# A change to a kernel

A Trainium2 kernel in raw Bass. Each change is traced through the code before it is run; then its result is given, and at the end why.

## The inputs

From the reference program:

~~~python
kernel_name = 'mk_early_fusion_d2_tok_img256_r4_e532ba'
~~~

The reference program's inputs, by name, type and shape:

~~~text
x: float32 [4, 64, 128, 64]
txt: float32 [4, 77, 64]
L0_tok_W: float32 [64, 1152]
L0_attn_Wq: float32 [64, 64]
L0_attn_bq: float32 [64]
L0_attn_Wk: float32 [64, 64]
L0_attn_bk: float32 [64]
L0_attn_Wv: float32 [64, 64]
L0_attn_bv: float32 [64]
L0_attn_Wg: float32 [64, 192]
L0_attn_bg: float32 [192]
L0_attn_input_bias: float32 [64]
L0_attn_norm_scale: float32 [64]
L0_ffn_Wr: float32 [64, 8]
L0_ffn_br: float32 [8]
L0_ffn_W1: float32 [8, 64, 64]
L0_ffn_b1: float32 [8, 64]
L0_ffn_g1: float32 [8, 64]
L0_ffn_be1: float32 [8, 64]
L0_ffn_m1: float32 [8, 64]
L0_ffn_v1: float32 [8, 64]
L0_ffn_W2: float32 [8, 64, 64]
L0_ffn_b2: float32 [8, 64]
L0_ffn_g2: float32 [8, 64]
L0_ffn_be2: float32 [8, 64]
L0_ffn_m2: float32 [8, 64]
L0_ffn_v2: float32 [8, 64]
L0_ffn_Wo: float32 [8, 64, 64]
L0_ffn_bo: float32 [8, 64]
L1_attn_W_in: float32 [256, 64]
L1_attn_conv_w: float32 [128, 4]
L1_attn_conv_b: float32 [128]
L1_attn_W_xproj: float32 [80, 128]
L1_attn_W_dt: float32 [128, 16]
L1_attn_b_dt: float32 [128]
L1_attn_A_log: float32 [128, 32]
L1_attn_D: float32 [128]
L1_attn_W_out: float32 [64, 128]
L1_attn_W_ff1: float32 [32, 64]
L1_attn_b_ff1: float32 [32]
L1_attn_W_ff2: float32 [64, 32]
L1_attn_b_ff2: float32 [64]
L1_ffn_attention_mask: float32 [8, 1, 1, 1024]
L1_ffn_wr: float32 [64, 1]
L1_ffn_br: float32 [1]
L1_ffn_w1: float32 [64, 256]
L1_ffn_b1: float32 [256]
L1_ffn_w2: float32 [256, 64]
L1_ffn_b2: float32 [64]
~~~

## The kernel

This version passes the check below. Parts that the changes do not touch are left out, as marked.

~~~python
import math
from contextlib import ExitStack
import numpy as np
import concourse.bass as bass
from concourse import mybir
F32 = mybir.dt.float32
BF16 = mybir.dt.bfloat16
ALU = mybir.AluOpType
ACT = mybir.ActivationFunctionType
AX_X = mybir.AxisListType.X
B, C, T, V = 4, 64, 128, 64
D = 64
PATCH, STRIDE, PAD = 16, 8, 8
NP_ = (T + PAD - PATCH) // STRIDE + 1
NF = PATCH // 2 + 1
assert PATCH == 2 * STRIDE and T == NP_ * STRIDE
RH = STRIDE // 2
TXT = 77
TOK = V * NP_
S = TOK + TXT
NPAIR = B // 2
L = 16
NC = -(-S // L)
SP = NC * L
NG = 3
G = SP // NG
CG = NC // NG
HC = 64 // L
E = 8
DI, DS, DTR, KC = 128, 32, 16, 4
NPS = 4
NS = DS // (2 * NPS)
NSEG = B * NG
HM = 32
HF = 256
KEEP = max(1, int(0.5 * S)) - 1
NT = -(-S // 128)
LAST = S - 128 * (NT - 1)
LASTP = SP - 128 * (NT - 1)
RMS_SCALE = 2.0 ** -30
EDGE = 2.0 ** -7
assert G <= 512 and NC % NG == 0 and SP == NG * G
OG = 7
NOG = -(-D // OG)
WEIGHTS = [("Wq", 128), ("Wk", 128), ("Wv", 128), ("Wi", 128), ("Wf", 128), ("Wo", 128), ("Wr", E), ("ebias", 128),
           ("Win", 4 * DI), ("XB", 128), ("XC", 128), ("XD", 128), ("WdtT", DI), ("WoutT", 2 * 128), ("FF1", 128),
           ("FF2", 128), ("wr", 2 * 128), ("w1", 2 * HF), ("w2", 2 * D), ("ident", 128), ("ones", 128),
           ("cmask", HC), ("hmask", 2), ("eyes", DS), ("eyes8", E), ("after", 128), ("order", NT), ("b2row", D), ("brow", E), ("A_log", DS),
           ("conv_w", KC), ("cols", 16)]
EXPERTS = [("E1", E * 128), ("E2", E * 128), ("E3", E * 128)]
COLS = ["bq", "bk", "bv", "bi", "bf", "bo", "ib", "ns", "br", "conv_b", "b_dt", "Dm", "ff1b", "ff2b", "b1a", "b1b"]
BN = ["b1", "b2", "g1", "g2", "be1", "be2", "m1", "m2", "v1", "v2"]
def places(sizes):
    at, out = 0, {}
    for name, n in sizes:
        out[name] = (at, n)
        at += n
    return out, at
def build(nc, x, txt, wdft, wts, wexp, bn, out, dbg=None):
    lay, nw = places(WEIGHTS)
    elay, ne = places(EXPERTS)
    with ExitStack() as ctx:
        def sb(name, shape, dt=F32):
            return ctx.enter_context(nc.sbuf_tensor(name, shape, dt))
        sems = {}
        def s(name):
            if name not in sems:
                sems[name] = ctx.enter_context(nc.semaphore(name))
            return sems[name]
        PS = ctx.enter_context(nc.psum_tensor("PS", [128, 8, 512], F32))
        W_ = sb("weights", [128, nw])
        def w(name):
            a, n = lay[name]
            return W_[:, a:a + n]
        def col(name):
            a = lay["cols"][0] + COLS.index(name)
            return W_[:, a:a + 1]
        H = sb("hidden", [128, NPAIR, SP])
        pool_ = sb("pair_arrays", [128, 10, NPAIR, SP])
        P1, P2, P3, P4, P5, P6, P7, P8, P9, P10 = (pool_[:, i] for i in range(10))
        big = sb("big", [128, 2 * NPAIR * D * NC])
        Wt = sb("token_weights", [128, PATCH * 128])
        bnw = sb("bn_params", [128, len(BN), E])
# ... lines 84 to 96 left out
        dram_decay = nc.dram_tensor("decay_rows", [NPAIR, 2, D * NC], F32, kind="Internal").ap()
# ... lines 98 to 104 left out
        WV = [P4, P8]
        ve, dfw, hr = P1, P5, P6
        DBC = big[:, 0:NPAIR * D * NC].rearrange("p (a n) -> p a n", a=NPAIR)
        UM = big[:, NPAIR * D * NC:].rearrange("p (a n) -> p a n", a=NPAIR)
        UMc = big[:, NPAIR * D * NC:].rearrange("p (a i c) -> p a i c", a=NPAIR, i=D)
        lagmem = big[:, NPAIR * D * NC:]
        prod = [lagmem[:, i * SP:(i + 1) * SP] for i in range(4)]
        term = [lagmem[:, (4 + i) * SP:(5 + i) * SP] for i in range(2)]
        rows_t = [Wt[:, i * 256:(i + 1) * 256] for i in range(2)]
        spread = [Wt[:, 512 + i * 256:768 + i * 256] for i in range(4)]
        khalf = [Wt[:, 1536 + i * 256:1792 + i * 256].rearrange("p (b h j) -> p b h j", b=2, h=2) for i in range(2)]
        qdiag = [a.rearrange("p a t -> p (a t)").rearrange("p (c b r) -> p c b r", b=2, r=L) for a in (P8, P10)]
        INTER_BANKS = (4, 5, 0, 1, 2, 3)
        CB = 512 // (2 * L)
        IB = -(-(NC - 1) // CB)
        NL = NPAIR * L
        EW = big[:, 0:ne]
        def ew(name, e):
            a = elay[name][0] + e * 128
            return EW[:, a:a + 128]
        def twin(a, i):
            return a.rearrange("p a t -> p (a t)")[:, i * NPAIR * G:(i + 1) * NPAIR * G].rearrange("p (a t) -> p a t", a=NPAIR)
# ... lines 127 to 131 left out
        part_bf = [gate[:, 1024 + i * 64:1024 + i * 64 + NT * E // 2].bitcast(BF16).rearrange("p (j e) -> p j e", e=E)
                   for i in range(2)]
        wTb = P5[:, 1, 0:SP // 2].bitcast(BF16)
        wT = P5[:, 0, :]
        pick8 = big[:, ne:ne + E * 64].bitcast(BF16)
        tstart = [min(128 * j, SP - 128) for j in range(NT)]
        def batch_array(i, b):
            return big[:, (4 * i + b) * SP:(4 * i + b + 1) * SP]
        assert 16 * SP <= 2 * NPAIR * D * NC
        SBC = pool_[:, 3:5].rearrange("p s a t -> p s (a t)").bitcast(BF16)
        def bc(b):
            return SBC[:, :, b * SP:(b + 1) * SP]
        pick = Wt[:, :].bitcast(BF16)
        diagD = sb("D_diagonal", [128, 128])
# ... lines 146 to 148 left out
        dlo = [dlo_sb[:, i, :] for i in range(2)]
        resid = [P6, P7]
        expo, frelu, logs = (P8, P9), (P1, P10), (P2, P3)
        def pair_of(i, p):
            return big[:, (4 * i + 2 * p) * SP:(4 * i + 2 * p + 2) * SP].rearrange("q (b t) -> q b t", b=2)
        ring_mem = [pool_[:, a:b].rearrange("p s a t -> p (s a t)") for a, b in ((5, 9), (0, 3))]
        def ring(mem, i):
            n = 2 * NPS * G
            return [ring_mem[mem][:, i * n:(i + 1) * n].rearrange("p (c h t) -> p c h t", c=NPS, h=2)[:, c] for c in range(NPS)]
        hbuf, hcbuf, cbuf, decays, bx = ring(0, 0), ring(0, 1), ring(0, 2), ring(1, 0), ring(1, 1)
        B_BANKS = (2, 6)
        carry = sb("scan_carry", [128, DS])
        def at(i, seg):
            return big[:, 4 * i * SP + seg * G:4 * i * SP + (seg + 1) * G]
        TOK_BANKS = ((0, 1, 2), (3, 6, 7), (4, 5, 6), (7, 0, 1))
        wrow = [(P5, P6)[b // 2][:, b % 2] for b in range(B)]
        hid = [P7, P8, P9, P10]
        RES = big[:, 0:B * NT * D].rearrange("p (b j d) -> p b j d", b=B, j=NT)
        beats = [big[:, 4096 + i * 640:4096 + i * 640 + SP // 2].bitcast(BF16) for i in range(3)]
        later = Wt[:, 0:SP]
        ROWS = [(128, [(b, 4 * i + j) for j in range(4)]) for b in range(B) for i in range(2)] + \
               [(LAST, [(b, NT - 1) for b in range(B)])]
        RANK_BANKS = (3, 6)
        RESID = [(p, j, nj, n) for p in range(NPAIR) for j, nj, n in ((0, 4, 128), (4, 4, 128), (NT - 1, 1, LAST))]
        groups = [(p, k) for p in range(NPAIR) for k in range(NG)]
        NGR = len(groups)
        def cols(k):
            return slice(k * G, (k + 1) * G)
        def half(b):
            return slice(64 * (b % 2), 64 * (b % 2) + 64)
        def block_pieces(b, h):
            b0, b1, b2 = TOK_BANKS[b]
            return [(b0, 1, 0, 7), (b1, 0, 7, 8), (b2, 0, 15, 1)] if h else [(b0, 0, 0, 8), (b1, 0, 8, 8)]
        def chunks(a):
            return a.rearrange("p (c r) -> p c r", r=L)
        def stepper(eng, name):
            n = [0]
            def step(ins):
                n[0] += 1
                ins.then_inc(s(name), 1)
                eng.wait_ge(s(name), n[0])
            return step
        def seq_of(e):
            return e * 128, min(128, SP - e * 128)
        def ln_mean(pe, n, g):
            p, k = groups[g]
            if g >= 2:
                pe.wait_ge(s("ln_centred"), NGR * (n - 1) + g - 1)
            nc.tensor.matmul(PS[:, g % 2, 0:G], w("ones"), H[:, p, cols(k)], start=True, stop=True).then_inc(s("ln_mean"), 1)
        def ln_var(pe, n, g, sq):
            p, k = groups[g]
            pe.wait_ge(s("ln_sq"), NGR * (n - 1) + g + 1)
            if g >= 2:
                pe.wait_ge(s("ln_ln"), NGR * (n - 1) + g - 1)
            nc.tensor.matmul(PS[:, 2 + g % 2, 0:G], w("ones"), sq[:, p, cols(k)], start=True, stop=True).then_inc(s("ln_var"), 1)
        def ln_square(act, n, g, xc, sq):
            p, k = groups[g]
            act.wait_ge(s("ln_centred"), NGR * (n - 1) + g + 1)
            nc.scalar.activation(sq[:, p, cols(k)], xc[:, p, cols(k)], ACT.Square).then_inc(s("ln_sq"), 1)
        def ln_log(act, n, g, rs):
            p, k = groups[g]
            act.wait_ge(s("ln_var"), NGR * (n - 1) + g + 1)
            nc.scalar.activation(rs[:, p, cols(k)], PS[:, 2 + g % 2, 0:G], ACT.Ln, bias=EPS5, scale=1.0 / D).then_inc(s("ln_ln"), 1)
        def ln_root(act, n, gs, rs):
            act.wait_ge(s("ln_ln"), NGR * (n - 1) + gs[-1] + 1)
            for g in gs:
                p, k = groups[g]
                nc.scalar.activation(rs[:, p, cols(k)], rs[:, p, cols(k)], ACT.Exp, scale=-0.5).then_inc(s("ln_rs"), 1)
        def ln_centre(dve, n, g, xc):
            p, k = groups[g]
            dve.wait_ge(s("ln_mean"), NGR * (n - 1) + g + 1)
            nc.vector.scalar_tensor_tensor(xc[:, p, cols(k)], PS[:, g % 2, 0:G], -1.0 / D, H[:, p, cols(k)],
                                           ALU.mult, ALU.add).then_inc(s("ln_centred"), 1)
        def ln_scale(dve, n, g, xc, rs):
            p, k = groups[g]
            dve.wait_ge(s("ln_rs"), NGR * (n - 1) + g + 1)
            nc.vector.tensor_tensor(xc[:, p, cols(k)], xc[:, p, cols(k)], rs[:, p, cols(k)], ALU.mult).then_inc(s("ln_out"), 1)
        def ln_pe(pe, n, ready, sq):
            for g in range(NGR + 1):
                if g < NGR:
                    ready(g)
                    ln_mean(pe, n, g)
                if g >= 1:
                    ln_var(pe, n, g - 1, sq)
        def ln_act(act, n, xc, sq, rs):
            for g in range(NGR + 1):
                if g < NGR:
                    ln_square(act, n, g, xc, sq)
                if g >= 1:
                    ln_log(act, n, g - 1, rs)
            ln_root(act, n, range(NGR), rs)
        def ln_dve(dve, n, xc, rs):
            for g in range(NGR):
                ln_centre(dve, n, g, xc)
            for g in range(NGR):
                ln_scale(dve, n, g, xc, rs)
        block = ctx.enter_context(nc.Block())
        @block.sync
        def _(sp):
            sp.dma_start(P1.rearrange("p a t -> p (a t)")[:, 0:NOG * 128 + OG * PATCH], wdft).then_inc(s("w_dft_in"), 16)
            xv = x.rearrange("b c (m h r) v -> b h c m (r v)", h=2, r=RH)
            for b in range(B):
                for hh in range(2):
                    sp.dma_start(xs[half(hh), b, 0:NP_].rearrange("c m r v -> c m (r v)"), xv[b, hh]).then_inc(s(f"x_in{b}"), 16)
                if b == 0:
                    sp.dma_start(W_[:, :], wts).then_inc(s("w_in"), 16)
                    sp.dma_start(txt_sb[:, :].rearrange("t (b d) -> t b d", b=B),
                                 txt.rearrange("b t d -> t b d")).then_inc(s("txt_in"), 16)
            sp.dma_start(bnw[:, :, :].rearrange("p a b -> p (a b)"), bn).then_inc(s("bn_in"), 16)
            sp.wait_ge(s("dend_ready"), 1)
            for p in range(NPAIR):
# ... lines 260 to 267 left out
            sp.wait_ge(s("states"), NPAIR)
            sp.dma_start(EW, wexp).then_inc(s("experts_in"), 16)
            for x_, (n, members) in enumerate(ROWS):
                b, j = members[0]
# ... lines 272 to 279 left out
        def _(pe):
# ... lines 281 to 286 left out
            def tokens_pe(b):
                pe.wait_ge(s(f"x_in{b}"), 32)
                for i, (m0, nm) in enumerate(((0, 8), (8, 8), (NP_, 1))):
                    if nm == 1:
                        pe.wait_ge(s("x_pad"), b + 1)
                    for q in range(RH):
                        last = nc.tensor.matmul(PS[:, TOK_BANKS[b][i], 0:nm * V], Wtok[:, q].rearrange("p h o -> p (h o)"),
                                                xs[:, b, m0:m0 + nm, q, :], start=(q == 0), stop=(q == RH - 1))
                last.then_inc(s("tok_ps"), 1)
# ... lines 296 to 353 left out
            def turn(u):
                p, (t0, n) = u // NT, seq_of(u % NT)
                if u >= 2:
                    pe.wait_ge(s("rows_ev"), u - 1)
                nc.tensor.transpose(PS[0:n, 6 + u % 2, 0:128], ve[:, p, t0:t0 + n], w("ident"))
                nc.tensor.transpose(PS[0:n, 6 + u % 2, 128:256], k_[:, p, t0:t0 + n], w("ident")).then_inc(s("rows_ps"), 1)
            def chunks_of(x_):
                i = x_ % IB
                return range(1 + i * CB, min(1 + (i + 1) * CB, NC))
# ... lines 363 to 406 left out
            def ready2(g):
                pe.wait_ge(s("mlstm_out"), g + 1)
# ... lines 409 to 422 left out
            NX = NG * E
            def layer1(n):
                if n >= 1:
                    pe.wait_ge(s("h1_ev"), n)
                for p in range(NPAIR):
                    last = nc.tensor.matmul(PS[:, 2 + p, 0:G], ew("E1", n % E), P1[:, p, cols(n // E)],
                                            start=True, stop=True)
                last.then_inc(s("l1_ps"), 1)
            def layer2(n):
                pe.wait_ge(s("h1_ev"), n + 1)
                if n >= 1:
                    pe.wait_ge(s("h2_ev"), n)
                for p in range(NPAIR):
                    last = nc.tensor.matmul(PS[:, 4 + p, 0:G], ew("E2", n % E), twin(h1b, n % 2)[:, p, :],
                                            start=True, stop=True)
                last.then_inc(s("l2_ps"), 1)
            def spread_weight(n):
                if n >= 2:
                    pe.wait_ge(s("hw_ready"), n - 1)
                nc.tensor.matmul(PS[:, 6 + n % 2, 0:G], pick8[:, (n % E) * 128:(n % E + 1) * 128], wTb[:, cols(n // E)],
                                 start=True, stop=True).then_inc(s("spread_w"), 1)
            def layer3(n):
                k, e = n // E, n % E
                pe.wait_ge(s("hw_ready"), n + 1)
                if e == 0 and k >= 1:
                    pe.wait_ge(s("ffn_out"), k)
                for p in range(NPAIR):
                    last = nc.tensor.matmul(PS[:, p, 0:G], ew("E3", e), twin(hwb, n % 2)[:, p, :],
                                            start=(e == 0), stop=False)
                    if e == E - 1:
                        pe.wait_ge(s("bias_weights"), 1)
                        last = nc.tensor.matmul(PS[:, p, 0:G], w("ebias"), wT[:, cols(k)], start=False, stop=True)
                last.then_inc(s("l3_ps"), 1)
# ... lines 456 to 465 left out
            def ready3(g):
                pe.wait_ge(s("ffn_out"), g % NG + 1)
                if g == 0:
                    pe.wait_ge(s("ffn_out"), NG)
# ... lines 470 to 484 left out
            for m in range(B * NG + 1):
                if m < B * NG:
# ... lines 487 to 489 left out
                    if m >= 2:
                        pe.wait_ge(s("bc_left"), m - 1)
                        pe.wait_ge(s("dlo_ev"), m - 1)
                    nc.tensor.matmul(PS[:, 4 + m % 2, 0:G], w("XD"), u, start=True, stop=True).then_inc(s("dlo_ps"), 1)
# ... lines 494 to 507 left out
            def spread_pair(kind, seg, n, c):
                bank = 4 if kind else B_BANKS[c % 2]
                for h in range(2):
                    last = nc.tensor.matmul(PS[:, bank + h, 0:G], pick[:, bass.ds((n * (2 * NPS) + (2 * c + h)) * 128, 128)],
                                            SBC[:, kind, seg * G:(seg + 1) * G], start=True, stop=True)
                return last
            def add_y(seg, n, c, h, stop):
                if h == 0:
                    pe.wait_ge(s("hc_ready"), n * NPS + (NPS * NS * seg + c + 1))
                last = nc.tensor.matmul(PS[:, seg % 2, 0:G], w("ident"), hcbuf[c][:, h, :],
                                        start=False, stop=stop, skip_group_check=True)
                if h:
                    last.then_inc(s("y_added"), 1)
# ... lines 521 to 568 left out
            def ready4(g):
                pe.wait_ge(s("mamba_out"), g + 1)
            ln_pe(pe, 4, ready4, P2)
            pe.wait_ge(s("ln_out"), 4 * NGR)
            def weight_rows(b):
                for k in range(NG):
                    m = b * NG + k
                    if m >= 2:
                        pe.wait_ge(s("wrow_ev"), m - 1)
                    nc.tensor.matmul(PS[:, m % 2, 0:G], w("wr")[:, (b % 2) * 128:(b % 2 + 1) * 128], P1[:, b // 2, cols(k)],
                                     start=True, stop=True).then_inc(s("wrow_ps"), 1)
            def weight_columns(b):
                pe.wait_ge(s("wrow_ev"), NG * (b + 1))
                if b:
                    pe.wait_ge(s("wcol_ev"), b)
                for j in range(NT):
                    t0, n = j * 128, (128 if j < NT - 1 else LAST)
                    last = nc.tensor.transpose(PS[0:n, 2, b * NT + j:b * NT + j + 1], wrow[b][0:1, t0:t0 + n],
                                               w("ident")[0:1, 0:1])
                last.then_inc(s("wcol_ps"), 1)
# ... lines 589 to 593 left out
            def fill(b):
                steps = [[] for _ in range(NT)]
                for y in range(2 * NG):
                    steps[y].append((hidden, (b, y)))
                if b == 0:
                    for i in range(len(RESID)):
                        steps[i + 1].append((residual_rows, (i,)))
                else:
                    steps[1].append((rows_out, (2 * (b - 1),)))
                    steps[4].append((rows_out, (2 * (b - 1) + 1,)))
                return steps
            def hidden(b, y):
                m = b * 2 * NG + y
                if m >= 2:
                    pe.wait_ge(s("hid_ready"), m - 1)
                nc.tensor.matmul(PS[:, 4 + m % 2, 0:G], w("w1")[:, (b % 2) * HF + (y // NG) * 128:(b % 2) * HF + (y // NG + 1) * 128],
                                 P1[:, b // 2, cols(y % NG)], start=True, stop=True).then_inc(s("hid_ps"), 1)
            def residual_rows(i):
                pr, j0, nj, n = RESID[i]
                pe.wait_ge(s("residual"), 1)
                pe.wait_ge(s("wrow_ev"), B * NG)
                if i >= 2:
                    pe.wait_ge(s("resid_ev"), i - 1)
                for j in range(nj):
                    last = nc.tensor.transpose(PS[0:n, i % 2, j * 128:(j + 1) * 128],
                                               P4[:, pr, (j0 + j) * 128:(j0 + j) * 128 + n], w("ident"))
                last.then_inc(s("resid_ps"), 1)
# ... lines 621 to 652 left out
        def _(act):
            step = stepper(act, "act_step")
            def f(o, i, fn, **kw):
                return nc.scalar.activation(o, i, fn, **kw)
            act.wait_ge(s("const_ready"), 1)
            def pad(b):
                act.wait_ge(s(f"x_in{b}"), 32)
                for hh in range(2):
                    ins = f(xs[half(hh), b, NP_], xs[64:128, b, NP_ - 1, RH - 1:RH, :].to_broadcast([64, RH, V]), ACT.Copy)
                ins.then_inc(s("x_pad"), 1)
            def shift_block(b):
                act.wait_ge(s("tok_ps"), b + 1)
                for bank, m, n, nm in block_pieces(b, 1 - b % 2):
                    ins = f(shifted[half(b), b // 2, n * V:(n + nm) * V], PS[half(1 - b), bank, m * V:(m + nm) * V], ACT.Copy)
                ins.then_inc(s("tok_shift"), 1)
# ... lines 668 to 717 left out
            for n in range(NL):
# ... lines 719 to 721 left out
                f(chunks(ve[:, p, :])[:, :, L - 1 - lag], chunks(WV[lag % 2][:, p, :])[:, :, L - 1],
                  ACT.Copy).then_inc(s("lag_ve"), 1)
            act.wait_ge(s("lag_sum"), NL - NPAIR)
            act.wait_ge(s("lag_ps"), NL)
            for u in range(NPAIR * NT + 1):
                if u < NPAIR * NT:
                    n = seq_of(u % NT)[1]
                    act.wait_ge(s("rows_ps"), u + 1)
                    if u >= 2:
                        act.wait_ge(s("spread_ready"), 2 * (u - 1))
                        act.wait_ge(s("khalf_ready"), u - 1)
                    f(rows_t[u % 2][0:n, :], PS[0:n, 6 + u % 2, 0:256], ACT.Copy).then_inc(s("rows_ev"), 1)
                if u >= 1:
                    p, j = (u - 1) // NT, (u - 1) % NT
                    ncs = seq_of(j)[1] // L
                    for b2 in range(2):
                        y = 2 * (u - 1) + b2
                        act.wait_ge(s("u_mm"), y + 1)
                        for hh in range(2):
                            nch = min(HC, ncs - hh * HC)
                            c0 = 8 * j + hh * HC
                            ins = f(UMc[half(b2), p, :, c0:c0 + nch],
                                    PS[half(hh), y % 4, 0:nch * D].rearrange("q (c i) -> q i c", i=D), ACT.Copy)
                        ins.then_inc(s("u_ev"), 1)
            for p in range(NPAIR):
                for i in range(IB):
                    c0, c1 = 1 + i * CB, min(1 + (i + 1) * CB, NC)
                    act.wait_ge(s("inter_ps"), p * IB + i + 1)
                    for b2 in range(2):
                        ins = f(WV[0][half(b2), p, c0 * L:c1 * L].rearrange("q (c r) -> q c r", r=L),
                                PS[0:64, INTER_BANKS[(p * IB + i) % 6], 0:(c1 - c0) * 2 * L].rearrange("q (c b r) -> q c b r", b=2, r=L)[:, :, b2],
                                ACT.Copy)
                    ins.then_inc(s("inter_moved"), 1)
            for p in range(NPAIR):
# ... lines 756 to 770 left out
            def hidden1(n):
                act.wait_ge(s("l1_ps"), n + 1)
                if n >= 2:
                    act.wait_ge(s("l2_ps"), n - 1)
                e = n % E
                f(twin(h1b, n % 2), PS[:, 2:4, 0:G], ACT.Relu, bias=bnb[:, 0, e:e + 1],
                  scale=bns[:, 0, e:e + 1]).then_inc(s("h1_ev"), 1)
            def hidden2(n):
                act.wait_ge(s("l2_ps"), n + 1)
                if n >= 2:
                    act.wait_ge(s("hw_ready"), n - 1)
                e = n % E
                f(twin(h2b, n % 2), PS[:, 4:6, 0:G], ACT.Relu, bias=bnb[:, 1, e:e + 1],
                  scale=bns[:, 1, e:e + 1]).then_inc(s("h2_ev"), 1)
            hidden1(0)
            for n in range(NG * E):
                hidden2(n)
                if n + 1 < NG * E:
                    hidden1(n + 1)
            f(aneg[:, :], w("A_log"), ACT.Exp).then_inc(s("a_exp"), 1)
            ln_act(act, 3, P1, P2, P3)
            for b in range(B):
                for k in range(NG):
                    m = b * NG + k
                    act.wait_ge(s("z_ps"), m + 1)
                    f(batch_array(3, b)[:, cols(k)], PS[:, 2 + m % 2, 0:G], ACT.Silu).then_inc(s("z_ev"), 1)
                act.wait_ge(s("conv_ready"), b + 1)
                f(batch_array(0, b), conv[b % 2], ACT.Silu, bias=col("conv_b")).then_inc(s("u_ready"), 1)
            def mid_part(b):
                act.wait_ge(s("bc_left"), NG * (b + 1))
                f(bc(b)[64:128], resid[b % 2][64:128], ACT.Copy).then_inc(s("bc_mid"), 1)
            def logarithms(p):
                act.wait_ge(s("dt_abs"), 2 * NG * (p + 1))
                f(expo[p], expo[p], ACT.Exp, scale=-1.0).then_inc(s("dt_exp"), 1)
                act.wait_ge(s("dt_exp"), p + 1)
                f(logs[p], expo[p], ACT.Ln, bias=ONE).then_inc(s("dt_log"), 1)
            for m in range(B * NG + 1):
                if m < B * NG:
                    b, k = m // NG, m % NG
                    act.wait_ge(s("dlo_ps"), m + 1)
                    if m >= 2:
                        act.wait_ge(s("dt_ps"), m - 1)
                    f(dlo[m % 2], PS[:, 4 + m % 2, 0:G], ACT.Copy).then_inc(s("dlo_ev"), 1)
                    act.wait_ge(s("bc_ps"), m + 1)
                    f(bc(b)[:, :, cols(k)], PS[:, 2 * (m % 2):2 * (m % 2) + 2, 0:G], ACT.Copy).then_inc(s("bc_high"), 1)
                if m >= 1:
                    b, k = (m - 1) // NG, (m - 1) % NG
                    act.wait_ge(s("dt_ps"), m)
                    f(expo[b // 2][:, b % 2, cols(k)], PS[:, 6 + (m - 1) % 2, 0:G], ACT.Abs,
                      bias=col("b_dt")).then_inc(s("dt_abs"), 1)
                if m >= NG and m % NG == 1:
                    mid_part((m - 1) // NG - 1)
                if m == 2 * NG:
                    logarithms(0)
            mid_part(B - 1)
            logarithms(1)
            act.wait_ge(s("a_ready"), 1)
            act.wait_ge(s("dt_ready"), NPAIR)
            act.wait_ge(s("bc_ready"), B)
            def step_act(seg, n, first):
                early = first and seg == 0
                for c in range(NPS):
                    for h in range(2):
                        act.wait_ge(s("a_ready"), 1)
                        if not early:
                            act.wait_ge(s("scanned"), n * 2 * NPS + (2 * NPS * (NS * seg - 1) + 2 * c + h + 1))
                        f(decays[c][:, h, :], at(1, seg), ACT.Exp,
                          scale=aneg[:, bass.ds(n * (2 * NPS) + (2 * c + h), 1)]).then_inc(s("decay"), 1)
                    if not early:
                        act.wait_ge(s("hc_ready"), n * NPS + (NPS * (NS * seg - 1) + c + 1))
                    act.wait_ge(s("c_spread"), n * NPS + (NPS * NS * seg + c + 1))
                    f(cbuf[c], PS[:, 4:6, 0:G], ACT.Copy).then_inc(s("c_copied"), 1)
            for seg in range(NSEG):
                step_act(seg, 0, True)
                with act.Fori(1, NS) as n:
                    step_act(seg, n, False)
            for g in range(NGR + 2):
                if g < NGR:
                    p, k = groups[g]
                    act.wait_ge(s("mo_ps"), g + 1)
                    f(P1[:, p, cols(k)], PS[:, g % 2, 0:G], ACT.Copy).then_inc(s("mo_ev"), 1)
                if g >= 2:
                    p, k = groups[g - 2]
# ... lines 854 to 856 left out
            def weight_columns(b):
                act.wait_ge(s("wcol_ps"), b + 1)
                f(wcol[:, b, 0:NT - 1], PS[:, 2, b * NT:b * NT + NT - 1], ACT.Copy)
                f(wcol[0:LAST, b, NT - 1:NT], PS[0:LAST, 2, b * NT + NT - 1:b * NT + NT], ACT.Copy).then_inc(s("wcol_ev"), 1)
            for b in range(B):
                for k in range(NG):
# ... lines 863 to 868 left out
            def residual_part(i):
                pr, j0, nj, n = RESID[i]
                act.wait_ge(s("resid_ps"), i + 1)
                f(RES[0:n, 2 * pr:2 * pr + 2, j0:j0 + nj, :].rearrange("q b j d -> q j b d"),
                  PS[0:n, i % 2, 0:nj * 128].rearrange("q (j b d) -> q j b d", j=nj, b=2), ACT.Copy).then_inc(s("resid_ev"), 1)
            for b in range(B):
                for y in range(2 * NG):
                    m = b * 2 * NG + y
                    act.wait_ge(s("hid_ps"), m + 1)
                    f(hid[b][:, y // NG, cols(y % NG)], PS[:, 4 + m % 2, 0:G], ACT.Gelu_apprx_tanh,
                      bias=col("b1a" if y < NG else "b1b")).then_inc(s("hid_ready"), 1)
                    if b == 0 and y:
                        residual_part(y - 1)
                if b == 0:
                    residual_part(len(RESID) - 1)
        @block.gpsimd
        def _(pool):
            step = stepper(pool, "pool_step")
            def forward_decays():
                pool.wait_ge(s("ik_ready"), 1)
                pool.wait_ge(s("iv_ready"), 1)
                pool.wait_ge(s("lag_prod"), NL // 2 + 1)
                fc, dc = (a.rearrange("p a (c r) -> p a c r", r=L) for a in (fs, dfw))
                step(nc.gpsimd.tensor_copy(dc[:, :, :, 0], fc[:, :, :, 0]))
                for r in range(1, L):
                    step(nc.gpsimd.tensor_tensor(dc[:, :, :, r], dc[:, :, :, r - 1], fc[:, :, :, r], ALU.mult))
                step(nc.gpsimd.tensor_copy(dend[:, :, :], dc[:, :, :, L - 1]))
                nc.gpsimd.memset(dend[:, :, 0:1], 0.0).then_inc(s("dend_ready"), 1)
                pool.wait_ge(s("dend_ready"), 1)
            pool.wait_ge(s("qkv_ev"), 3 * NGR)
            pool.wait_ge(s("tok_ps"), 4)
            for n in range(NL):
                lag, p = n // NPAIR, n % NPAIR
                if n >= 4:
                    pool.wait_ge(s("lag_ps"), n - 3)
                nc.gpsimd.tensor_tensor(prod[n % 4][:, 0:NC * (L - lag)].rearrange("p (c r) -> p c r", r=L - lag),
                                        chunks(q_[:, p, :])[:, :, lag:L], chunks(k_[:, p, :])[:, :, 0:L - lag],
                                        ALU.mult).then_inc(s("lag_prod"), 1)
                if n == 3:
                    pool.wait_ge(s("factors"), 2)
                    nc.gpsimd.tensor_tensor(v_, v_, li, ALU.mult).then_inc(s("iv_ready"), 1)
                if n == NL // 2:
                    forward_decays()
            pool.wait_ge(s("lag_read"), NL)
            pool.wait_ge(s("lag_ve"), NL)
            for p in range(NPAIR):
                step(nc.gpsimd.memset((P8, P10)[p], 0.0))
                for b2 in range(2):
                    ins = nc.gpsimd.tensor_copy(qdiag[p][half(b2), :, b2], chunks(q_[half(b2), p, :]))
                ins.then_inc(s("qdiag_ready"), 1)
                pool.wait_ge(s("qdiag_ready"), p + 1)
            pool.wait_ge(s("states"), NPAIR)
            nc.gpsimd.tensor_copy(pick8.rearrange("p (e m) -> p e m", e=E),
                                  w("eyes8").unsqueeze(2).to_broadcast([128, E, 128])).then_inc(s("experts_zero"), 1)
            pool.wait_ge(s("gated"), NPAIR)
            pool.wait_ge(s("experts_zero"), 1)
            nc.gpsimd.memset(P5, 0.0).then_inc(s("experts_zero"), 1)
            pool.wait_ge(s("u_mm"), 4 * NT)
            pool.wait_ge(s("experts_zero"), 2)
            nc.gpsimd.tensor_copy(pick.rearrange("p (e m) -> p e m", e=DS),
                                  w("eyes").unsqueeze(2).to_broadcast([128, DS, 128])).then_inc(s("pick_ready"), 1)
            pool.wait_ge(s("gateT"), 2)
            nc.gpsimd.tensor_copy(wT[0:32], wTb[0:32]).then_inc(s("bias_weights"), 1)
            for p in range(NPAIR):
                pool.wait_ge(s("series"), p + 1)
                nc.gpsimd.tensor_tensor(pair_of(1, p), pair_of(1, p), pair_of(2, p), ALU.mult).then_inc(s("series_mid"), 1)
                pool.wait_ge(s("dt_sum"), p + 1)
                bs = slice(0, 2 - p)
                nc.gpsimd.tensor_tensor(pair_of(2, p)[:, bs], pair_of(1, p)[:, bs], pair_of(0, p)[:, bs],
                                        ALU.mult).then_inc(s("dt_ready"), 1)
            def step_pool(seg, n, first):
                early = first and seg == 0
                for c in range(NPS):
                    pool.wait_ge(s("scanned"), n * 2 * NPS + (2 * NPS * NS * seg + 2 * c + 2))
                    if seg % NG < NG - 1:
                        nc.gpsimd.tensor_copy(carry[:, bass.ds(n * (2 * NPS) + 2 * c, 2)], hbuf[c][:, :, G - 1]).then_inc(s("carried"), 1)
                    pool.wait_ge(s("c_copied"), n * NPS + (NPS * NS * seg + c + 1))
                    if not early:
                        pool.wait_ge(s("y_added"), n * NPS + (NPS * (NS * seg - 1) + c + 1))
                    nc.gpsimd.tensor_tensor(hcbuf[c], hbuf[c], cbuf[c], ALU.mult).then_inc(s("hc_ready"), 1)
            for seg in range(NSEG):
                step_pool(seg, 0, True)
                with pool.Fori(1, NS) as n:
                    step_pool(seg, n, False)
            pool.wait_ge(s("b_spread"), NPS * NS * NSEG)
            pool.wait_ge(s("c_spread"), NPS * NS * NSEG)
            nc.gpsimd.memset(later[:, 128:SP], 1.0)
            nc.gpsimd.tensor_copy(later[:, 0:128], w("after")).then_inc(s("later_ready"), 1)
            pool.wait_ge(s("ln_out"), 4 * NGR)
            nc.gpsimd.tensor_tensor(P4, H[:, :, :], P1, ALU.add).then_inc(s("residual"), 1)
        @block.vector
        def _(dve):
            step = stepper(dve, "dve_step")
            tt = nc.vector.tensor_tensor
            stt = nc.vector.scalar_tensor_tensor
# ... lines 964 to 968 left out
            nc.vector.memset(EPS3, 1e-3).then_inc(s("const_ready"), 1)
            nc.vector.memset(H[:, :, S:SP], 0.0).then_inc(s("txt_ev"), 1)
            dve.wait_ge(s("wtok_ps"), 1)
            for hh in range(2):
# ... lines 973 to 978 left out
            def tokens_dve(b):
                dve.wait_ge(s("tok_shift"), b + 1)
                Hp = H[half(b), b // 2, 0:TOK].rearrange("q (v n) -> q n v", n=NP_)
                for bank, m, n, nm in block_pieces(b, b % 2):
                    ins = tt(Hp[:, n:n + nm], PS[half(b), bank, m * V:(m + nm) * V].rearrange("q (n v) -> q n v", v=V),
                             shifted[half(b), b // 2, n * V:(n + nm) * V].rearrange("q (n v) -> q n v", v=V), ALU.add)
                ins.then_inc(s("tokens"), 1)
            tokens_dve(0)
            dve.wait_ge(s("w_in"), 16)
            step(tt(gbias[:, 0:1], col("bi"), col("ib"), ALU.add))
            ts(gbias[:, 0:1], gbias[:, 0:1], 0.1, None, ALU.mult).then_inc(s("gbias_ready"), 1)
            dve.wait_ge(s("txt_ps"), 1)
            nc.vector.tensor_copy(H[:, :, TOK:S], PS[:, 4, 0:NPAIR * TXT].rearrange("q (a t) -> q a t", a=NPAIR)
                                  ).then_inc(s("txt_ev"), 1)
            def qkv(p):
                dve.wait_ge(s("ln_out"), (p + 1) * NG)
                dve.wait_ge(s("ln_var"), (p + 1) * NG)
                for r, (dst, bias, scale) in enumerate(((q_, "bq", 1.0), (k_, "bk", float(D) ** -0.5), (v_, "bv", 1.0))):
                    for k in range(NG):
                        m = (p * 3 + r) * NG + k
                        dve.wait_ge(s("qkv_ps"), m + 1)
                        ts(dst[:, p, cols(k)], PS[:, 6 + m % 2, 0:G], col(bias), scale, ALU.add, ALU.mult).then_inc(s("qkv_ev"), 1)
# ... lines 1001 to 1016 left out
            dve.wait_ge(s("gates_ev"), 3 * NGR - NG)
            step(ts(li, li, 10.0, None, ALU.mult))
            dve.wait_ge(s("softplus"), 1)
            step(stt(lf, lf, -1.0, r_, ALU.mult, ALU.subtract))
            for p in range(NPAIR):
                step(nc.vector.tensor_tensor_scan(m_[:, p, :], lf[:, p, :], li[:, p, :], 0.0, ALU.add, ALU.max))
            nc.vector.tensor_copy(fs[:, :, 0:1], lf[:, :, 0:1])
            step(tt(fs[:, :, 1:], lf[:, :, 1:], m_[:, :, 0:SP - 1], ALU.add))
            tt(fs, fs, m_, ALU.subtract).then_inc(s("exponents"), 1)
            tt(li, li, m_, ALU.subtract).then_inc(s("exponents"), 1)
# ... lines 1027 to 1032 left out
            dve.wait_ge(s("den_ev"), NGR)
            ts(rden, rden, 1e-6, None, ALU.max).then_inc(s("den_max"), 1)
            dve.wait_ge(s("iv_ready"), 1)
            for n in range(NL):
# ... lines 1037 to 1058 left out
            def state_scan(p):
                dve.wait_ge(s("decay_in"), 64)
                dve.wait_ge(s("u_ev"), 2 * NT * (p + 1))
                nc.vector.tensor_tensor_scan(UM[:, p, :], DBC[:, p, :], UM[:, p, :], 0.0, ALU.mult,
                                             ALU.add).then_inc(s("states"), 1)
# ... lines 1064 to 1123 left out
            dve.wait_ge(s("gateT"), 1)
            nc.vector.tensor_copy(wTb[0:32, SP - 128:SP], PS[0:32, 7, 0:128]).then_inc(s("gateT"), 1)
            dve.wait_ge(s("ln_out"), 2 * NGR)
            for n in range(NG * E + 1):
                if n < NG * E:
# ... lines 1129 to 1132 left out
                    tt(twin(hwb, n % 2), twin(h2b, n % 2), PS[:, 6 + n % 2:7 + n % 2, 0:G].to_broadcast([128, NPAIR, G]),
                       ALU.mult).then_inc(s("hw_ready"), 1)
                if n and n % E == 0:
                    k = n // E - 1
                    dve.wait_ge(s("l3_ps"), n)
# ... lines 1138 to 1140 left out
            dve.wait_ge(s("a_exp"), 1)
            ts(aneg[:, :], aneg[:, :], -1.0, None, ALU.mult).then_inc(s("a_ready"), 1)
            dve.wait_ge(s("ln_out"), 3 * NGR)
            ts(diagD[:, :], w("ident"), col("Dm"), None, ALU.mult).then_inc(s("diag_ready"), 1)
            for i in range(2):
                step(nc.vector.memset(xcp[i][:, 0:KC - 1], 0.0))
            for b in range(B):
# ... lines 1148 to 1155 left out
                cw = w("conv_w")
                step(ts(conv[b % 2], xp[:, 0:SP], cw[:, 0:1], None, ALU.mult))
                for j in range(1, KC):
                    ins = stt(conv[b % 2], xp[:, j:j + SP], cw[:, j:j + 1], conv[b % 2], ALU.mult, ALU.add)
                    if j < KC - 1:
                        step(ins)
                ins.then_inc(s("conv_ready"), 1)
            dve.wait_ge(s("z_ps"), B * NG)
            dve.wait_ge(s("u_ready"), B)
            def softplus(p, part):
                dt, low = pair_of(1, p), pair_of(2, p)
                if part == 0:
                    dve.wait_ge(s("dt_exp"), p + 1)
                    step(ts(low, expo[p], EDGE, None, ALU.min))
                    ts(dt, low, 1.0 / 3.0, -0.5, ALU.mult, ALU.add).then_inc(s("series"), 1)
                    if p:
                        low_part(B - 1)
                    dve.wait_ge(s("dt_log"), p + 1)
                    step(ts(logs[p], logs[p], -math.log1p(EDGE), 0.0, ALU.add, ALU.max))
                    tt(frelu[p], frelu[p], logs[p], ALU.add).then_inc(s("dt_large"), 1)
                else:
                    dve.wait_ge(s("series_mid"), p + 1)
                    step(stt(dt, dt, 1.0, low, ALU.add, ALU.mult))
                    dve.wait_ge(s("dt_large"), p + 1)
                    tt(dt, dt, frelu[p], ALU.add).then_inc(s("dt_sum"), 1)
                    if p:
                        dve.wait_ge(s("dt_sum"), p + 1)
                        tt(low[:, 1], dt[:, 1], pair_of(0, p)[:, 1], ALU.mult).then_inc(s("dt_u_last"), 1)
            def low_part(b):
                dve.wait_ge(s("bc_mid"), b + 1)
                tt(bc(b)[96:128], resid[b % 2][96:128], bc(b)[96:128], ALU.subtract).then_inc(s("bc_ready"), 1)
            for m in range(B * NG + 1):
                if m < B * NG:
                    b, k = m // NG, m % NG
                    if b >= 2 and k == 0:
                        dve.wait_ge(s("bc_ready"), b - 1)
                    dve.wait_ge(s("bc_high"), m + 1)
                    tt(resid[b % 2][:, :, cols(k)], PS[:, 2 * (m % 2):2 * (m % 2) + 2, 0:G], bc(b)[:, :, cols(k)],
                       ALU.subtract).then_inc(s("bc_left"), 1)
                if m >= 1:
                    b, k = (m - 1) // NG, (m - 1) % NG
                    dve.wait_ge(s("dt_abs"), m)
                    ts(frelu[b // 2][:, b % 2, cols(k)], PS[:, 6 + (m - 1) % 2, 0:G], col("b_dt"), 0.0,
                       ALU.add, ALU.max).then_inc(s("dt_relu"), 1)
                if m >= NG + 2 and m % NG == 2:
                    low_part(m // NG - 1)
                if m == 2 * NG + 2:
                    softplus(0, 0)
                if m == 3 * NG + 2:
                    softplus(0, 1)
            softplus(1, 0)
            softplus(1, 1)
            dve.wait_ge(s("bc_ready"), B)
            dve.wait_ge(s("dt_ready"), NPAIR)
            dve.wait_ge(s("dt_u_last"), 1)
            def input_term(seg, n, c, early):
                if not early:
                    dve.wait_ge(s("scanned"), n * 2 * NPS + (2 * NPS * (NS * seg - 1) + 2 * c + 2))
                dve.wait_ge(s("b_spread"), n * NPS + (NPS * NS * seg + c + 1))
                bank = B_BANKS[c % 2]
                tt(bx[c], at(2, seg).unsqueeze(1).to_broadcast([128, 2, G]), PS[:, bank:bank + 2, 0:G],
                   ALU.mult).then_inc(s("b_used"), 1)
            def scan_pair(seg, n, c, early):
                b, k = seg // NG, seg % NG
                dve.wait_ge(s("b_used"), n * NPS + (NPS * NS * seg + c + 1))
                if not early:
                    dve.wait_ge(s("hc_ready"), n * NPS + (NPS * (NS * seg - 1) + c + 1))
                if k:
                    dve.wait_ge(s("carried"), n * NPS + (NPS * NS * ((NG - 1) * b + k - 1) + c + 1))
                for h in range(2):
                    dve.wait_ge(s("decay"), n * 2 * NPS + (2 * NPS * NS * seg + 2 * c + h + 1))
                    nc.vector.tensor_tensor_scan(hbuf[c][:, h, :], decays[c][:, h, :], bx[c][:, h, :],
                                                 carry[:, bass.ds(n * (2 * NPS) + (2 * c + h), 1)] if k else 0.0, ALU.mult,
                                                 ALU.add).then_inc(s("scanned"), 1)
            def step_dve(seg, n, before, number=None):
                early = number == 0 and seg == 0
                for c in range(NPS):
                    input_term(seg, n, c, early)
                    if c:
                        scan_pair(seg, n, c - 1, early)
                    elif before is not None:
                        scan_pair(*before, NPS - 1, number == 1 and seg == 0)
            def finish_y(seg):
                dve.wait_ge(s("y_added"), NPS * NS * (seg + 1))
                tt(at(3, seg), at(3, seg), PS[:, seg % 2, 0:G], ALU.mult).then_inc(s("ys_ready"), 1)
            for seg in range(NSEG):
                step_dve(seg, 0, (seg - 1, NS - 1) if seg else None, 0)
                step_dve(seg, 1, (seg, 0), 1)
                if seg:
# ... lines 1245 to 1249 left out
            for g in range(NGR + 2):
                if 1 <= g <= NGR:
                    p, k = groups[g - 1]
                    dve.wait_ge(s("ff1_ps"), g)
                    ts(P2[:, p, cols(k)], PS[:, 2 + (g - 1) % 2, 0:G], col("ff1b"), None,
                       ALU.add).then_inc(s("ff1_ev"), 1)
                    dve.wait_ge(s("ff1_ev"), g)
# ... lines 1257 to 1270 left out
            def select(b):
                dve.wait_ge(s("rank_ps"), NT * (b + 1))
                dve.wait_ge(s("beats_ready"), NT * (b + 1))
                for a, n in ((slice(0, NT - 1), 128), (slice(NT - 1, NT), LAST)):
                    sv = sel3[0:n, b, a]
                    step(tt(sv, PS[0:n, RANK_BANKS[b % 2], a], lost3[0:n, b, a], ALU.subtract))
                    step(tt(sv, sv, w("order")[0:n, a], ALU.is_lt))
                    last = tt(sv, sv, wcol[0:n, b, a], ALU.mult)
                    if n == 128:
                        step(last)
                last.then_inc(s("sel_ready"), 1)
            def rows_of(x_):
                n, members = ROWS[x_]
                b, j = members[0]
                if n == 128:
                    weight, rows = sel3[:, b, j:j + 4], RES[:, b, j:j + 4, :]
                else:
                    weight, rows = sel3[0:n, :, NT - 1], RES[0:n, :, NT - 1, :]
                y = ytmp[0:n, x_ % 2]
# ... lines 1290 to 1296 left out
            for b in range(B):
                dve.wait_ge(s("wcol_ev"), b + 1)
                dve.wait_ge(s("wrow_ev"), NG * (b + 1))
                for j in range(NT):
                    t0, n = j * 128, (128 if j < NT - 1 else LAST)
                    x_ = b * NT + j
                    if x_ >= 3:
# ... lines 1304 to 1315 left out
def pack(inputs):
    f = {k: np.asarray(v) for k, v in inputs.items()}
    z = np.float32
    def diag2(a):
        o = np.zeros((2 * a.shape[0], 2 * a.shape[1]), z)
        o[:a.shape[0], :a.shape[1]] = a
        o[a.shape[0]:, a.shape[1]:] = a
        return o
    def twice(a):
        return np.concatenate([a, a], 0)
    def rows(a):
        o = np.zeros((128, a.shape[1]), z)
        o[:a.shape[0]] = a
        return o
    def wide(a):
        return np.ascontiguousarray(rows(a.T).T)
    def column(v):
        return rows(v.reshape(-1, 1))
# ... lines 1334 to 1343 left out
    parts = {
        "Wq": diag2(f["L0_attn_Wq"]), "Wk": diag2(f["L0_attn_Wk"]), "Wv": diag2(f["L0_attn_Wv"]),
        "Wi": diag2(wg[:, 0:D]), "Wf": diag2(wg[:, D:2 * D]), "Wo": diag2(wg[:, 2 * D:]),
        "Wr": twice(f["L0_ffn_Wr"]), "ebias": rows(np.tile(f["L0_ffn_bo"], (3, 2))),
# ... lines 1348 to 1358 left out
        "b2row": np.tile(f["L1_ffn_b2"], (128, 1)), "brow": np.tile(f["L0_ffn_br"], (128, 1)),
        "A_log": f["L1_attn_A_log"], "conv_w": f["L1_attn_conv_w"],
    }
    two = {"bq": f["L0_attn_bq"], "bk": f["L0_attn_bk"], "bv": f["L0_attn_bv"], "bi": bg[0:D], "bf": bg[D:2 * D],
           "bo": bg[2 * D:], "ib": f["L0_attn_input_bias"], "ns": f["L0_attn_norm_scale"],
           "ff1b": f["L1_attn_b_ff1"], "ff2b": f["L1_attn_b_ff2"], "br": np.tile(f["L1_ffn_br"], 64)}
    one = {"conv_b": f["L1_attn_conv_b"], "b_dt": f["L1_attn_b_dt"], "Dm": f["L1_attn_D"],
           "b1a": f["L1_ffn_b1"][0:128], "b1b": f["L1_ffn_b1"][128:]}
    parts["cols"] = np.concatenate([column(np.concatenate([two[n]] * 2) if n in two else one[n]) for n in COLS], 1)
    wts = np.concatenate([parts[n] for n, _ in WEIGHTS], 1)
    wexp = np.concatenate([diag2(f[f"L0_ffn_{n}"][e]) for n in ("W1", "W2", "Wo") for e in range(E)], 1)
    bn = np.concatenate([twice(f[f"L0_ffn_{n}"].T) for n in BN], 1)
# ... lines 1371 to 1380 left out
def kernel(**inputs):
    import concourse.bacc as bacc
    from concourse.bass_utils import run_bass_kernel_spmd
    nc = bacc.Bacc("TRN2", target_bir_lowering=False, num_devices=1)
    arrays = {k: np.ascontiguousarray(v) for k, v in pack(inputs).items()}
    args = {k: nc.dram_tensor(f"in_{k}", a.shape, mybir.dt.from_np(a.dtype), kind="ExternalInput").ap()
            for k, a in arrays.items()}
    out = nc.dram_tensor("out_h", (B, S, D), F32, kind="ExternalOutput").ap()
    build(nc, out=out, **args)
    r = run_bass_kernel_spmd(nc, [{f"in_{k}": a for k, a in arrays.items()}], core_ids=[0])
    return r.results[0]["out_h"]
~~~

## The check

Each version is built for the chip and then run in the instruction-level simulator with its race detector on. The run must end, and the outputs must be finite and agree with the reference within bounds. A version can fail by a data race, a semaphore race, a deadlock, NaN or inf, wrong values, a read of memory that it has not written, or a refusal by the build. The simulator fills memory that was never written with NaN and refuses most reads of bytes that still belong to an earlier tile.

## Change 1, to the kernel above

~~~diff
--- before.py
+++ after.py
@@ -36,7 +36,6 @@
 KEEP = max(1, int(0.5 * S)) - 1
 NT = -(-S // 128)
 LAST = S - 128 * (NT - 1)
-LASTP = SP - 128 * (NT - 1)
 RMS_SCALE = 2.0 ** -30
 EDGE = 2.0 ** -7
 assert G <= 512 and NC % NG == 0 and SP == NG * G
@@ -56,7 +55,7 @@
         out[name] = (at, n)
         at += n
     return out, at
-def build(nc, x, txt, wdft, wts, wexp, bn, out, dbg=None):
+def build(nc, x, txt, wdft, wts, wexp, bn, out):
     lay, nw = places(WEIGHTS)
     elay, ne = places(EXPERTS)
     with ExitStack() as ctx:
@@ -796,9 +795,6 @@
                     f(batch_array(3, b)[:, cols(k)], PS[:, 2 + m % 2, 0:G], ACT.Silu).then_inc(s("z_ev"), 1)
                 act.wait_ge(s("conv_ready"), b + 1)
                 f(batch_array(0, b), conv[b % 2], ACT.Silu, bias=col("conv_b")).then_inc(s("u_ready"), 1)
-            def mid_part(b):
-                act.wait_ge(s("bc_left"), NG * (b + 1))
-                f(bc(b)[64:128], resid[b % 2][64:128], ACT.Copy).then_inc(s("bc_mid"), 1)
             def logarithms(p):
                 act.wait_ge(s("dt_abs"), 2 * NG * (p + 1))
                 f(expo[p], expo[p], ACT.Exp, scale=-1.0).then_inc(s("dt_exp"), 1)
@@ -818,11 +814,10 @@
                     act.wait_ge(s("dt_ps"), m)
                     f(expo[b // 2][:, b % 2, cols(k)], PS[:, 6 + (m - 1) % 2, 0:G], ACT.Abs,
                       bias=col("b_dt")).then_inc(s("dt_abs"), 1)
-                if m >= NG and m % NG == 1:
-                    mid_part((m - 1) // NG - 1)
                 if m == 2 * NG:
                     logarithms(0)
-            mid_part(B - 1)
+            act.wait_ge(s("bc_left"), NG * B)
+            f(bc(B - 1)[64:128], resid[(B - 1) % 2][64:128], ACT.Copy).then_inc(s("bc_mid_last"), 1)
             logarithms(1)
             act.wait_ge(s("a_ready"), 1)
             act.wait_ge(s("dt_ready"), NPAIR)
@@ -929,13 +924,19 @@
                                   w("eyes").unsqueeze(2).to_broadcast([128, DS, 128])).then_inc(s("pick_ready"), 1)
             pool.wait_ge(s("gateT"), 2)
             nc.gpsimd.tensor_copy(wT[0:32], wTb[0:32]).then_inc(s("bias_weights"), 1)
+            for b in range(B - 1):
+                pool.wait_ge(s("bc_left"), NG * (b + 1))
+                nc.gpsimd.tensor_copy(bc(b)[64:128], resid[b % 2][64:128]).then_inc(s("bc_mid"), 1)
+                pool.wait_ge(s("bc_mid"), b + 1)
             for p in range(NPAIR):
                 pool.wait_ge(s("series"), p + 1)
                 nc.gpsimd.tensor_tensor(pair_of(1, p), pair_of(1, p), pair_of(2, p), ALU.mult).then_inc(s("series_mid"), 1)
+                pool.wait_ge(s("series_mid"), p + 1)
                 pool.wait_ge(s("dt_sum"), p + 1)
                 bs = slice(0, 2 - p)
                 nc.gpsimd.tensor_tensor(pair_of(2, p)[:, bs], pair_of(1, p)[:, bs], pair_of(0, p)[:, bs],
                                         ALU.mult).then_inc(s("dt_ready"), 1)
+                pool.wait_ge(s("dt_ready"), p + 1)
             def step_pool(seg, n, first):
                 early = first and seg == 0
                 for c in range(NPS):
@@ -1182,7 +1183,10 @@
                         dve.wait_ge(s("dt_sum"), p + 1)
                         tt(low[:, 1], dt[:, 1], pair_of(0, p)[:, 1], ALU.mult).then_inc(s("dt_u_last"), 1)
             def low_part(b):
-                dve.wait_ge(s("bc_mid"), b + 1)
+                if b < B - 1:
+                    dve.wait_ge(s("bc_mid"), b + 1)
+                else:
+                    dve.wait_ge(s("bc_mid_last"), 1)
                 tt(bc(b)[96:128], resid[b % 2][96:128], bc(b)[96:128], ALU.subtract).then_inc(s("bc_ready"), 1)
             for m in range(B * NG + 1):
                 if m < B * NG:
~~~

### Trace

1. The diff, hunk by hunk.
 - `LASTP` goes, and so does the parameter `dbg` of `build`. No buffers are touched.
 - ACT: `mid_part` goes, with its wait on `bc_left` and its increment of `bc_mid`.
 - ACT: the in-loop calls go. After the loop one copy stays, for b = 3: it waits `bc_left` 12, reads `resid[1]`, writes `bc(3)[64:128]` and increments the new `bc_mid_last`.
 - Pool: after the `bias_weights` copy, a loop over b = 0, 1, 2 copies `resid[b % 2][64:128]` into `bc(b)[64:128]`, increments `bc_mid` and waits on it.
 - Pool: self-waits on `series_mid` and `dt_ready` are added.
 - DVE: `low_part(3)` waits `bc_mid_last` 1; the others keep `bc_mid`.

2. Removed names. The printed call is `build(nc, out=out, **args)`, with no `dbg`. No printed line uses `LASTP`; `seq_of` forms `SP - e * 128` itself. Whether an unprinted line uses either name cannot be seen.

3. Sizes. S = 64·8 + 77 = 589, NC = 37 by ceiling, so SP = 592. But `NC % NG == 0` is asserted with NG = 3, and 37 fails it. Resolved: NP_ = (128 + 8 − 16)//8 + 1 = 16, because T is 128. So TOK = 1024, S = 1101, NC = 69, SP = 1104, G = 368 and NT = 9. The asserts hold, and m runs 0 to 12.

4. Legality of the Pool copy. The source `resid` is P6 or P7, fp32 SBUF, sliced to [64, 2, 1104]. The destination `bc(b)[64:128]` is bf16 SBUF, [64, 2, 1104], because `SBC` bitcasts P4 and P5 to 4·1104 columns per slot and `bc(b)` takes 1104 of them. The shapes agree, both start at partition 64, PSUM is not involved, and the conversion is the one the ACT copy made. Each Pool core handles its own 16 partitions, so no cross-core reading occurs inside it.

5. Who writes the bytes first? `bc(b)` is written by ACT (`bc_high`), then read by DVE in `tt(resid..., PS..., bc(b)..., ALU.subtract)`, which waits `bc_high` m + 1 and increments `bc_left`. Pool waits `bc_left` 3(b+1): 3 after m = 2, 6 after m = 5, 9 after m = 8. Each value means all three column groups of that batch have been written by ACT, read by DVE and left in `resid`. DVE alone increments `bc_left`, once per instruction, so nothing else can meet that wait. The Pool write therefore follows ACT's write and DVE's read.

6. Can ACT's later `bc_high` writes touch what Pool writes? While Pool copies batch 0, ACT is at m ≥ 3 and writes `bc(1)` or later, columns 1104 upward. `bc(0)` is columns 0 to 1103. The ranges are disjoint.

7. Is `resid` overwritten while Pool reads it? DVE starts b = 2 at m = 6 behind `dve.wait_ge(s("bc_ready"), b - 1)`, that is 1. `bc_ready` 1 comes from `low_part(0)` at m = 5, which waits `bc_mid` 1, the completion of Pool's copy. At m = 9 the wait is 2, from `low_part(1)` at m = 8, which waits `bc_mid` 2. Both reuses are covered. `low_part(b)` itself overwrites `bc(b)[96:128]` only after that wait.

8. Deadlock between Pool and DVE? Pool is in order and now sits before `series`.
 - m = 2: `bc_left` 3, Pool copies b = 0. m = 5: `low_part(0)` needs `bc_mid` 1, which needs only that 3.
 - m = 5 gives `bc_left` 6, before m = 8's `low_part(1)`.
 - m = 8: the `tt` gives `bc_left` 9, then `low_part(1)`, then `softplus(0, 0)` raises `series` to 1.
 - Pool copies b = 2 on `bc_left` 9, then passes `series` 1 and makes `series_mid` 1.
 - m = 11: `low_part(2)` needs `bc_mid` 3, `softplus(0, 1)` needs `series_mid` 1. Neither depends on anything DVE does later.
 - After the loop, `low_part(3)` in `softplus(1, 0)` needs `bc_mid_last`. ACT issues it on `bc_left` 12, reached at m = 11, before `logarithms(1)`.
 `softplus(1, 0)` also needs `dt_exp` 2 first, but ACT reaches it after its copy, whose wait DVE has already satisfied; `dt_abs` 12 is ACT's own. No cycle.

9. Could Pool arrive too late? Its nearest earlier waits are `gateT` 2 and the FFN preparation, all produced before the conv stage. No printed line there needs `bc_left`.

10. ACT loses waits on `bc_left` 3, 6 and 9 at m = 4, 7 and 10. Does anything lean on them? At m, ACT waits `bc_ps` m + 1, and PE writes those banks only behind `bc_left` m − 1, so ACT cannot run further ahead in PSUM. `dlo[m % 2]` is guarded by `dt_ps` m − 1. `logarithms(0)` at m = 6 writes `logs[0]`, P2, last used in layer norm 3; ACT has already waited `conv_ready` 4, which follows DVE's use of P1 and P3 there, and the PE readers precede the `ln_out` that DVE then passes. `expo` lies in P8 and P9, apart from `resid` in P6 and P7. Where the buffers `conv` and `xcp` lie is left out, but DVE's conv work is behind `conv_ready` as well.

11. Semaphore races. `bc_mid` is now incremented by Pool alone, 1 to 3, and waited at 1 to 3 by Pool and DVE. `bc_mid_last` has one increment, on ACT. Mixing both engines on one name would have let either increment meet a wait; the split name avoids it. One further semaphore is allocated; the full count cannot be formed from the printed lines against the 256 that the Trainium skill's overview gives.

12. The added self-waits. `series_mid` p + 1 follows Pool's own increment; `dt_ready` p + 1 likewise, reaching 2 in total. Both are met as soon as that instruction completes, so they cannot block.

13. Later consumers. P6 to P9 become `hbuf`, `hcbuf` and `cbuf`. ACT waits `bc_ready` B and DVE the same before touching them. `bc_ready` 4 comes after `low_part` 0 to 3, which waited all of `bc_mid` 1, 2, 3 and `bc_mid_last`, so Pool's reads of P6 and P7 and its writes to rows 64 to 95 are complete. The PE wait ahead of `spread_pair` is left out; `bc_ready` keeps its old meaning and count of 4.

14. Last ACT copy. It overwrites `bc(3)[64:128]`, which ACT wrote earlier. `bc_left` 12 follows DVE's wait on `bc_high` 12, so that earlier write has completed. DVE does not write `resid[1]` again before the `low_part(3)` that waits on this copy.

15. Weighing. No fault was found. The riskiest new access is Pool's read of `resid[b % 2]` beside DVE's reuse two batches later, closed by `bc_ready` through `dve.wait_ge(s("bc_mid"), b + 1)`. The remaining doubt is over unprinted lines that might use `LASTP` or `dbg`. The forecast is a pass.

Verdict before the run: it passes the check (chance of passing: 91 in 100).

### Result

The version passed the check.

## Why change 1 passed

A near version failed with a data race:

~~~text
RaceCondition: Serialization hazard (Pool instruction with Q7 core 0 reading SBUF partitions 64-79 then Pool instruction with Q7 core 4 reading SBUF partitions 64-79): the earlier instruction is Pool instruction #69 and engine Pool is only synchronized with Pool instructions through #68 when the current instruction issues; two Q7 cores both reading, or both writing, the same 16 SBUF partitions at the same time can corrupt data and hang the Pool engine (seen on trn2 hardware). Make the Pool engine wait for the earlier instruction's completion before it issues the current one.
Earlier instruction:
[cut]
~~~

From that version to this one:

~~~diff
--- before.py
+++ after.py
@@ -928,11 +928,14 @@
                 pool.wait_ge(s("bc_left"), NG * (b + 1))
                 nc.gpsimd.tensor_copy(bc(b)[64:128], resid[b % 2][64:128]).then_inc(s("bc_mid"), 1)
+                pool.wait_ge(s("bc_mid"), b + 1)
             for p in range(NPAIR):
                 pool.wait_ge(s("series"), p + 1)
                 nc.gpsimd.tensor_tensor(pair_of(1, p), pair_of(1, p), pair_of(2, p), ALU.mult).then_inc(s("series_mid"), 1)
+                pool.wait_ge(s("series_mid"), p + 1)
                 pool.wait_ge(s("dt_sum"), p + 1)
                 bs = slice(0, 2 - p)
                 nc.gpsimd.tensor_tensor(pair_of(2, p)[:, bs], pair_of(1, p)[:, bs], pair_of(0, p)[:, bs],
                                         ALU.mult).then_inc(s("dt_ready"), 1)
+                pool.wait_ge(s("dt_ready"), p + 1)
             def step_pool(seg, n, first):
                 early = first and seg == 0
@@ -1199,6 +1202,6 @@
                     ts(frelu[b // 2][:, b % 2, cols(k)], PS[:, 6 + (m - 1) % 2, 0:G], col("b_dt"), 0.0,
                        ALU.add, ALU.max).then_inc(s("dt_relu"), 1)
-                if m >= NG + 2 and m % NG == 2 or m == B * NG:
-                    low_part((m - 2) // NG - 1)
+                if m >= NG + 2 and m % NG == 2:
+                    low_part(m // NG - 1)
                 if m == 2 * NG + 2:
                     softplus(0, 0)
~~~

The new Pool copy starts at partition 64, and the settled core map counts from there: core 0 serves 64–79. The following `tensor_tensor` on `pair_of(1, p)` covers all 128 partitions, so core 4 serves 64–79. The message states the deciding rule: two Q7 cores must not read, or write, the same 16 partitions at once. The Trainium skill's GPSIMD page adds that consecutive Pool instructions are not a barrier between cores.

What keeps it right is `pool.wait_ge(s("bc_mid"), b + 1)` after each copy. The near version lacks that line.

There, Pool's next wait was `series` 1. DVE raises it at m = 8, after `low_part(1)` has waited for `bc_mid` 2, so it proves the second copy complete but not the third. That fits "only synchronized with Pool instructions through #68": #69 is likely the b = 2 copy, and the current instruction the p = 0 product. The message does not name them by source line.

The other two added waits do not decide it. `dt_sum` p + 1 already follows `series_mid` p + 1, and the scan follows `dt_ready`. The near version also has the `m == B * NG` condition, which at m = 12 calls `low_part(2)` again; the message does not concern it, and its effect was not run.

On a chip. No chip run of this version is shown, and a pass in the simulator leaves that open.

The trace in hindsight. The forecast was right. Steps 5 to 8 close the data order and the cycle question, but the real Pool hazard was not seen. Step 4 is false: "Each Pool core handles its own 16 partitions" should read that cores are counted from the operand's start, so core 0 serves 64–79 here. Step 12 weighed the added waits only for blocking and missed that the one on `bc_mid` prevents the race. Step 15 named `resid` reuse as the riskiest access; the riskier place was the Pool product after the third copy.

Steps 2, 9, 10 and 13 leaned partly on left-out lines. The pass settles `LASTP`, `dbg` and the semaphore count for this build, and the order of the unprinted PE and conv work in simulation.

To carry over. When a Pool instruction starting at a partition other than 0 is placed before one starting at 0, map the cores from each start and check that Pool waits for the first to complete; a wait on another engine counts only if its chain leaves Pool synchronized through that instruction.
